# A change to a kernel

A Trainium2 kernel in raw Bass. Each change is traced through the code before it is run; then its result is given, and at the end why.

## The inputs

From the reference program:

~~~python
kernel_name = 'mk_dlrm_tower_d1_rec_r8_d1bef4'
~~~

The reference program's inputs, by name, type and shape:

~~~text
dense_ctx: float32 [2048, 16]
ids: int32 [2048, 26]
tbl_0: float32 [1250, 32]
tbl_1: float32 [1250, 32]
tbl_2: float32 [125000, 32]
tbl_3: float32 [125000, 32]
tbl_4: float32 [1000, 32]
tbl_5: float32 [1250, 32]
tbl_6: float32 [1250, 32]
tbl_7: float32 [1000, 32]
tbl_8: float32 [1250, 32]
tbl_9: float32 [1000, 32]
tbl_10: float32 [1250, 32]
tbl_11: float32 [12500, 32]
tbl_12: float32 [1250, 32]
tbl_13: float32 [12500, 32]
tbl_14: float32 [1250, 32]
tbl_15: float32 [125000, 32]
tbl_16: float32 [1250, 32]
tbl_17: float32 [1250, 32]
tbl_18: float32 [1250, 32]
tbl_19: float32 [1000, 32]
tbl_20: float32 [125000, 32]
tbl_21: float32 [12500, 32]
tbl_22: float32 [125000, 32]
tbl_23: float32 [12500, 32]
tbl_24: float32 [1000, 32]
tbl_25: float32 [1250, 32]
W_top1: float32 [272, 512]
b_top1: float32 [512]
W_top2: float32 [512, 256]
b_top2: float32 [256]
W_top3: float32 [256, 1]
L0_rec_W1: float32 [128, 26, 26]
L0_rec_b1: float32 [128]
L0_rec_W2: float32 [128, 128, 26]
L0_rec_b2: float32 [128]
~~~

## The kernel

This version passes the check below. Parts that the changes do not touch are left out, as marked.

~~~python
from contextlib import ExitStack
import concourse.bass as bass
from concourse import mybir
fp32 = mybir.dt.float32
int32 = mybir.dt.int32
bf16 = mybir.dt.bfloat16
fp32r = mybir.dt.float32r
ALU = mybir.AluOpType
ACT = mybir.ActivationFunctionType
NP = 128
B, F, K = 2048, 26, 32
H = 128
ND = 16
N1, N2 = 512, 256
TILES = B // NP
Q = NP // K
GROUPS = NP // Q
HALF = GROUPS // 2
UNIT = 2
UNITS = GROUPS // UNIT
BANK = 512
HF = F // 2
def tri(r):
    return r * (r + 1) // 2
NPAIR = tri(HF)
CONST = NPAIR
FIELD0 = 96
ROWS = FIELD0 + HF
ONE = F
TS = F + 1
GAP = CONST + 1
DEEP = NP - GAP
PIECES = [(7, 0, DEEP, 0, 0, 6), (11, DEEP, 2 * DEEP, 6, 0, 2),
          (10, DEEP, tri(11), 8, 0, 1), (2, 0, tri(3), 8, 30, 1),
          (9, DEEP, tri(10), 9, 0, 1), (4, 0, tri(5), 9, 19, 1),
          (8, DEEP, tri(9), 10, 0, 1), (5, 0, tri(6), 10, 9, 1), (11, 2 * DEEP, tri(12), 10, 30, 1),
          (6, 0, tri(7), 11, 0, 1), (1, 0, tri(2), 11, 28, 1), (0, 0, tri(1), 11, 31, 1),
          (12, 2 * DEEP, tri(13), 12, 0, 1), (3, 0, tri(4), 12, 19, 1)]
ROWS_OF = [GAP + max(at + hi - lo for _, lo, hi, slot, at, count in PIECES if slot <= nu < slot + count) for nu in range(HF)]
CROSS_GAP, CROSS_OWN = 2, HF - 4
CROSS_AT = [GAP, CONST]
CROSS_ROWS = CROSS_OWN * HF
V_ONE, V_CROSS, V_OTHER = 0, 2, 3
NV = V_OTHER + 2 * HF
PARTS = 3
SHORTS = 10
PER_BANK = 5
PACED = 11
def short_fields(rows):
    return sorted(range(F), key=lambda f: rows[f])[:SHORTS]
def build(nc, dense_ctx, ids, short_ids, tables, W_top1, b_top1, W_top2, b_top2, W_top3, W1, b1, W2, b2, out):
    ctx = ExitStack()
    with ctx:
        def sb(name, shape, dt=fp32):
            return ctx.enter_context(nc.sbuf_tensor(name, shape, dt))
        def sem(name):
            return ctx.enter_context(nc.semaphore(name))
        SHORT = short_fields([table.shape[0] for table in tables])
        short_rows_of = [tables[f].shape[0] for f in SHORT]
        SIZES = sorted(set(short_rows_of))
        CHUNK = max(n for n in range(1, NP + 1) if all(size % n == 0 for size in SIZES))
        CHUNKS = [size // CHUNK for size in SIZES]
        OF_SIZE = [[o for o in range(SHORTS) if short_rows_of[o] == size] for size in SIZES]
        FIRST_CHUNK = [sum(rows // CHUNK for rows in short_rows_of[:o]) for o in range(SHORTS + 1)]
        ALL_CHUNKS = FIRST_CHUNK[SHORTS]
        assert all(short_rows_of[o] <= short_rows_of[o + 1] for o in range(SHORTS - 1))
        BY_CHUNK = [min(o for o in range(SHORTS) if short_rows_of[o] > c * CHUNK) for c in range(CHUNKS[-1])]
        ONEHOT_AT = [sum(SHORTS - BY_CHUNK[d] for d in range(c)) for c in range(CHUNKS[-1] + 1)]
        BY_FIELD = sorted(SHORT)
        ROW_PARTS = [BY_FIELD[j:j + PER_BANK] for j in range(0, SHORTS, PER_BANK)]
        idx = sb("idx", [NP, TILES * F], int32)
        emb = [sb(f"emb{n}", [NP, F * K]) for n in range(2)]
        embT = [sb(f"embT{n}", [NP, GROUPS, F]) for n in range(2)]
        diag = sb("diag", [NP, GROUPS, Q, F + 1])
        PAIRS_SIZE, SPARE = 2 * HALF * 2 * ROWS, HF + 3
        work = sb("work", [NP, PAIRS_SIZE + SPARE * NP])
        pairs = work[:, 0:PAIRS_SIZE].rearrange("p (n g c x) -> p n g c x", n=2, g=HALF, c=2)
        spare = work[:, PAIRS_SIZE:PAIRS_SIZE + SPARE * NP].rearrange("p (s b) -> p s b", s=SPARE)
        crosses = spare[:, HF + 1:HF + 3, :]
        t_area = sb("t_area", [NP, 2 * 2 * TS * NP])
        tsum = t_area[:, :].rearrange("p (n s b) -> p n s b", n=2, s=2 * TS)
        v = sb("v", [NP, NV, H])
        ident = sb("ident", [NP, NP])
        top1_hi, top1_lo = (sb(f"top1_{part}", [NP, 2, N1], fp32r) for part in ("hi", "lo"))
        top1d = sb("top1d", [3 * K, N1 + N2], fp32r)
        top2_hi, top2_lo = (sb(f"top2_{part}", [NP, N1 // NP, N2], fp32r) for part in ("hi", "lo"))
        top3 = sb("top3", [NP, N2])
        b2k = sb("b2k", [NP, 1])
        denseT = sb("denseT", [3 * K, B], fp32r)
        z_hi, z_lo = (sb(f"z_{part}", [NP, 2, 2, NP], fp32r) for part in ("hi", "lo"))
        h1_hi, h1_lo = (sb(f"h1_{part}", [NP, N1], fp32r) for part in ("hi", "lo"))
        y = sb("y", [NP, TILES])
        zero = sb("zero", [NP, 1])
# ... lines 94 to 99 left out
        T_SIZE = 2 * TS * NP
        cut = [0, 0]
        def part_of_tsum(n, size):
            cut[n] += size
            assert cut[n] <= T_SIZE
            return t_area[:, n * T_SIZE + cut[n] - size:n * T_SIZE + cut[n]]
        w2raw = part_of_tsum(0, H * F).rearrange("p (i m) -> p i m", m=F)
        w1raw = part_of_tsum(0, F * F).rearrange("p (r c) -> p r c", c=F)
        MOVED = HF * F * HF
        moved = [area[:, 0:MOVED].rearrange("p (x y z) -> p x y z", x=HF, y=F) for area in (work, t_area)]
        assert MOVED <= PAIRS_SIZE and MOVED + HF * NP <= T_SIZE
        staged = [t_area[:, MOVED:MOVED + HF * NP].rearrange("p (m h) -> p m h", h=H), spare[:, 0:HF, :]]
        w2T = part_of_tsum(1, F * H).rearrange("p (m h) -> p m h", h=H)
        w1p = part_of_tsum(1, 2 * (NPAIR + 1)).rearrange("p (c x) -> p c x", c=2)
        w1s = [part_of_tsum(1, F * HF).rearrange("p (y z) -> p y z", y=F) for c in range(2)]
        onehot_words = onehot_area[:, :].bitcast(fp32)
        chunks_of = [len(of) * chunks for of, chunks in zip(OF_SIZE, CHUNKS)]
        table_at = [F * NPAIR + sum(chunks_of[:size]) * K for size in range(len(SIZES) + 1)]
        raw_tables = [onehot_words[0:CHUNK, lo:hi].rearrange("p (c k) -> p c k", k=K) for lo, hi in zip(table_at, table_at[1:])]
        assert len(SIZES) == 2 and table_at[-1] <= ALL_CHUNKS * NP // 2
        extra = [onehot_words[:, 0:F * NPAIR].rearrange("p (y x) -> p y x", y=F),
                 part_of_tsum(1, F * NPAIR).rearrange("p (y x) -> p y x", y=F)]
        dense_raw = part_of_tsum(1, TILES * ND).rearrange("p (t c) -> p t c", c=ND)
        dense = v[:, 0:TILES * 3 * K // H, :].rearrange("p s h -> p (s h)").rearrange("p (t c) -> p t c", c=3 * K)
        TOP_AT = TILES * 3 * K // H
        top_raw = v[0:3 * K, TOP_AT:TOP_AT + (N1 + N2) // H, :].rearrange("p s h -> p (s h)")
        ONES_AT = TOP_AT + (N1 + N2) // H
        ones_cross = v[:, ONES_AT:ONES_AT + 2, :]
        assert ONES_AT + 2 <= NV
        top1_raw, top2_raw = (spare[:, 8 * n:8 * n + 8, :].rearrange("p s b -> p (s b)").rearrange("p (a x) -> p a x", a=a)
                              for n, a in enumerate((2, N1 // NP)))
        last_h1_hi, last_h1_lo = (part[:, :, :, :].rearrange("p a n b -> p (a n b)") for part in (z_hi, z_lo))
        psum = ctx.enter_context(nc.psum_tensor("psum", [NP, 8, BANK], fp32))
        T_BANKS = 3
        z_ps = psum[:, 3, :]
        def h2_ps(t):
            return psum[:, 7 if isinstance(t, int) and t == TILES - 1 else 6, 0:N2]
        h1_ps = psum[:, 4:6, :].rearrange("p c (a n b) -> p (c a) n b", n=2, b=NP)
        def h1_parts(t):
            if isinstance(t, int) and t == TILES - 1:
                return last_h1_hi, last_h1_lo
            return h1_hi[:, :], h1_lo[:, :]
        def rows_ps(part):
            return psum[:, 7 - part, 0:PER_BANK * PARTS * K]
# ... lines 144 to 157 left out
        dve_own = sem("dve_own")
        sym_ready = sem("sym_ready")
        prep_full = sem("prep_full")
        prep_out = sem("prep_out")
        extra_ready = sem("extra_ready")
        consts_ready = sem("consts_ready")
        embT_ready, diag_ready = sem("embT_ready"), sem("diag_ready")
        pairs_ready = sem("pairs_ready")
        v_moved = [sem(f"v_moved{c}") for c in range(2)]
        packed = [sem(f"packed{n}") for n in range(2)]
        ones_ready = sem("ones_ready")
        t_full, t_out = sem("t_full"), sem("t_out")
        z_full, z_out = sem("z_full"), sem("z_out")
        h1_full, h1_out = sem("h1_full"), sem("h1_out")
        top1_in, top1_ready = sem("top1_in"), sem("top1_ready")
        top2_in, top2_ready = sem("top2_in"), sem("top2_ready")
        z_lo_ready, h1_lo_ready = sem("z_lo_ready"), sem("h1_lo_ready")
        h2_full, y_ready = sem("h2_full"), sem("y_ready")
        stored = sem("stored")
        def rows_in(i, n, c):
            later = sum(f // HF == c for f in range(F) if f not in SHORT)
            return 16 * (later * i + (HF if n == 0 else later))
        w2T_jobs = [range(m, min(m + 4, F)) for m in range(0, F, 4)]
        v_jobs = [([("one", c, 0, CROSS_AT[c] + CROSS_GAP * HF) for c in range(2)] + [("cross", 0, 0, CROSS_ROWS)],
                   [(c, 1, CROSS_AT[c] + CROSS_GAP * HF, v[:, V_ONE + c:V_ONE + c + 1, :]) for c in range(2)]
                   + [(2, 1, CROSS_ROWS, v[:, V_CROSS:V_CROSS + 1, :])])]
        JOBS_W1 = len(v_jobs)
        def other_jobs(c):
            jobs = []
            for lo in range(0, HF, 4):
                hi = min(lo + 4, HF)
                slot = V_OTHER + HF * c + lo
                jobs.append(([("other", c, nu, GAP) for nu in range(lo, hi)], [(0, hi - lo, GAP, v[:, slot:slot + hi - lo, :])]))
            return jobs
        def own_jobs(c):
            jobs = []
            for lo in range(0, HF, 4):
                mus = range(lo, min(lo + 4, HF))
                jobs.append(([("own", c, mu, tri(mu + 1)) for mu in mus],
                             [(mu - lo, 1, tri(mu + 1), staged[c][:, mu:mu + 1, :]) for mu in mus]))
            return jobs
        v_jobs += own_jobs(0) + other_jobs(0) + own_jobs(1) + other_jobs(1)
        JOBS_OWN = len(own_jobs(0))
        DENSE_JOBS = TILES * NP // BANK
        AFTER_W2T = DENSE_JOBS + len(w2T_jobs)
        AFTER_MOVED = AFTER_W2T + F
        AFTER_V0 = AFTER_MOVED + (JOBS_W1 + len(v_jobs)) // 2
        AFTER_V1 = AFTER_V0 + (len(v_jobs) - JOBS_W1) // 4
        PREPS = AFTER_MOVED + len(v_jobs)
        def prep_bank(n):
            return psum[:, 4 + n % 4, :]
        block = ctx.enter_context(nc.Block())
        @block.sync
        def _(eng):
            def load_ids_all(t):
                src = short_ids[:, bass.ts(t, NP)].rearrange("(o j) b -> o j b", o=1)
                eng.dma_start(ids_all[:, :, :], src.broadcast_to([CHUNK, SHORTS, NP])).then_inc(ids_in, 16)
            by_quadrant = ids.rearrange("(g q t) f -> q g (t f)", g=GROUPS, q=Q)
            for q in range(Q):
                eng.dma_start(idx[K * q:K * q + K, :], by_quadrant[q]).then_inc(idx_in, 16)
            eng.dma_start(dense_raw.rearrange("p t c -> p (t c)"), dense_ctx.rearrange("(p t) c -> p (t c)", p=NP))\
                .then_inc(dense_in, 16)
            eng.dma_start(w1raw.rearrange("p r c -> p (r c)"), W1.rearrange("h r c -> h (r c)")).then_inc(w1_in, 16)
            eng.dma_start(w2raw.rearrange("p i m -> p (i m)"), W2.rearrange("h i m -> h (i m)")).then_inc(w2_in, 16)
            eng.wait_ge(top_zero, 1)
            for at in (0, K, 2 * K):
                eng.dma_start(top_raw[at:at + ND, 0:N1], W_top1[2 * H:2 * H + ND, :]).then_inc(top_in, 16)
                eng.dma_start(top_raw[at + ND:at + ND + 1, N1:N1 + N2], b_top2.rearrange("(o n) -> o n", o=1)).then_inc(top_in, 16)
                eng.dma_start(top_raw[at + ND:at + ND + 1, 0:N1], b_top1.rearrange("(o n) -> o n", o=1)).then_inc(top_in, 16)
            for c in range(2):
                eng.dma_start(w1p[:, c, NPAIR:NPAIR + 1], b1.rearrange("(h o) -> h o", o=1)).then_inc(b1_in, 16)
            eng.dma_start(b2k[:, :], b2.rearrange("(h o) -> h o", o=1)).then_inc(b2_in, 16)
            for size, of in enumerate(OF_SIZE):
                for j, o in enumerate(of):
                    n = CHUNKS[size]
                    eng.dma_start(raw_tables[size][:, j * n:(j + 1) * n, :].rearrange("p c k -> p (c k)"),
                                  tables[SHORT[o]].rearrange("(p c) k -> p (c k)", c=n)).then_inc(short_in[size], 16)
            eng.dma_start(top1_raw, W_top1[0:2 * H, :].rearrange("(a p) n -> p a n", p=NP)).then_inc(top1_in, 16)
            eng.dma_start(top2_raw, W_top2.rearrange("(a p) n -> p a n", p=NP)).then_inc(top2_in, 16)
            load_ids_all(1)
            eng.dma_start(top3[:, :], W_top3.rearrange("n o -> o n").broadcast_to([NP, N2])).then_inc(top3_in, 16)
            for c in range(2):
                eng.wait_ge(prep_out, AFTER_V1 if c else AFTER_MOVED + JOBS_W1 + JOBS_OWN)
                for mu, lo, hi, slot, at, count in PIECES:
                    dst = V_OTHER + HF * c + slot
                    eng.dma_start(v[GAP + at:GAP + at + hi - lo, dst:dst + count, :],
                                  staged[c][lo:hi, mu:mu + count, :]).then_inc(v_moved[c], 16)
            def pack(t):
                n = t % 2
                eng.wait_ge(t_out, UNITS * (t + 1))
                for mu, lo, hi, slot, at, count in PIECES:
                    for c in range(2):
                        src, dst = c * TS + c * HF + mu, c * TS + (1 - c) * HF + slot
                        eng.dma_start(tsum[GAP + at:GAP + at + hi - lo, n, dst:dst + count, :],
                                      tsum[lo:hi, n, src:src + count, :]).then_inc(packed[n], 16)
                for j in range(HF):
                    src = tsum[FIELD0:ROWS, n, TS + HF + j, :]
                    if j < 2 * CROSS_GAP:
                        c, at = j // CROSS_GAP, CROSS_AT[j // CROSS_GAP] + HF * (j % CROSS_GAP)
                        eng.dma_start(tsum[at:at + HF, n, c * TS + ONE, :], src).then_inc(packed[n], 16)
                    else:
                        at = HF * (j - 2 * CROSS_GAP)
                        eng.dma_start(crosses[at:at + HF, n, :], src).then_inc(packed[n], 16)
            for t in range(1, TILES + 1):
                if t + 1 < TILES:
                    eng.wait_ge(left_ready, t)
                    load_ids_all(t + 1)
                pack(t - 1)
            eng.wait_ge(y_ready, TILES)
            eng.dma_start(out.rearrange("(p t) o -> p (t o)", p=NP), y[:, :]).then_inc(stored, 16)
            eng.wait_ge(stored, 16)
        PACK_MOVES = 2 * len(PIECES) + HF
        LOADS_TOP = 9
        @block.gpsimd
        def _(eng):
            eng.memset(ident[:, :], 0.0).then_inc(ident_zero, 1)
            eng.wait_ge(ident_zero, 1)
            eng.affine_select(out=ident[:, :], in_=ident[:, :], compare_op=ALU.not_equal, fill=1.0, base=0,
                              pattern=[[-1, NP]], channel_multiplier=1).then_inc(ident_ready, 1)
            for size, n in enumerate(CHUNKS):
                eng.iota(first_row_int[:, size:size + 1], pattern=[[0, 1]], base=0, channel_multiplier=n).then_inc(rows_known, 1)
            def gather(t, paced_by, marks):
                n = t % 2
                fields = [f for f in range(F) if f not in SHORT or isinstance(t, int) and t == 0]
                for j, f in enumerate(fields):
                    mark = marks(j)
                    if mark > 0 and (j == 0 or mark > marks(j - 1)):
                        eng.wait_ge(paced_by, mark)
                        eng.nop(nofuse=True)
                    eng.indirect_dma_start(
                        emb[n][:, f * K:(f + 1) * K], None, tables[f],
                        bass.IndirectOffsetOnAxis(ap=idx[:, t * F + f:t * F + f + 1], axis=0),
                    ).then_inc(gathered[n][f // HF], 16)
            eng.wait_ge(idx_in, 16 * Q)
            eng.nop(nofuse=True)
            gather(0, prep_full, lambda j: 0)
            gather(1, prep_full, lambda j: AFTER_W2T + HF + 2 * j)
            for t in range(2, TILES):
                eng.wait_ge(embT_ready, 2 * (t - 1))
                gather(t, t_full, lambda j, done=UNITS * (t - 2): done + 1 + min(j, PACED) * UNITS // PACED if j < PACED else 0)
        @block.vector
        def _(eng):
            own = 0
            nc.vector.memset(zero[:, :], 0.0).then_inc(zero_ready, 1)
            nc.vector.memset(top_raw[:, :], 0.0).then_inc(top_zero, 1)
            nc.vector.memset(dense, 1.0).then_inc(dve_own, 1)
            own += 1
            eng.wait_ge(dve_own, own)
            whole = dense[:, :, 2 * K:3 * K]
            eng.wait_ge(dense_in, 16)
            nc.vector.tensor_copy(dense[:, :, 2 * K:2 * K + ND], dense_raw).then_inc(dve_own, 1)
            own += 1
            eng.wait_ge(dve_own, own)
            nc.vector.tensor_copy(dense[:, :, 0:K].bitcast(fp32r), whole)
            nc.vector.tensor_copy(dense[:, :, K:2 * K].bitcast(fp32r), whole).then_inc(dve_own, 1)
            own += 1
            eng.wait_ge(dve_own, own)
            nc.vector.tensor_tensor(whole, whole, dense[:, :, 0:K], ALU.subtract).then_inc(dense_ready, 1)
            eng.wait_ge(w1_in, 16)
            diagonal = w1raw.rearrange("p r c -> p (r c)")[:, 0:F * F:F + 1]
            nc.vector.tensor_scalar(diagonal, diagonal, 0.5, None, ALU.mult).then_inc(dve_own, 1)
            own += 1
            eng.wait_ge(dve_own, own)
            w1t = w1raw.rearrange("p r c -> p c r")
            for c in range(2):
# ... lines 323 to 336 left out
            def make_onehot(t):
                eng.wait_ge(ids_in, 16 * t)
                for size, of in enumerate(OF_SIZE):
                    mine = slice(of[0], of[-1] + 1)
                    last = nc.vector.tensor_scalar(ids_left[:, mine, :], ids_all[:, mine, :],
                                                   first_row[0:CHUNK, size:size + 1], None, ALU.subtract)
                last.then_inc(left_ready, 1)
                eng.wait_ge(left_ready, t)
                for c in range(CHUNKS[-1]):
                    last = nc.vector.tensor_scalar(onehot[:, ONEHOT_AT[c]:ONEHOT_AT[c + 1], :], ids_left[:, BY_CHUNK[c]:SHORTS, :],
                                                   float(c), None, ALU.is_equal)
                last.then_inc(onehot_ready, 1)
            def make_rows(t, n):
                for part, fields in enumerate(ROW_PARTS):
                    eng.wait_ge(rows_full, 2 * (t - 1) + part + 1)
                    of_field = rows_ps(part).rearrange("p (j a k) -> p j k a", a=PARTS, k=K)
                    runs = [j for j, f in enumerate(fields) if j == 0 or fields[j - 1] != f - 1] + [PER_BANK]
                    for lo, hi in zip(runs, runs[1:]):
                        last = nc.vector.tensor_reduce(
                            emb[n][:, fields[lo] * K:(fields[lo] + hi - lo) * K].rearrange("p (j k) -> p j k", k=K),
                            of_field[:, lo:hi], mybir.AxisListType.X, ALU.add)
                last.then_inc(rows_ready, 1)
            eng.wait_ge(rows_known, len(SIZES))
            nc.vector.tensor_copy(first_row[:, :], first_row_int[:, :])
            def split_tables(size, own):
                raw, of = raw_tables[size], OF_SIZE[size]
                eng.wait_ge(short_in[size], 16 * len(of))
                mine = slice(FIRST_CHUNK[of[0]], FIRST_CHUNK[of[-1] + 1])
                for part in range(PARTS):
                    nc.vector.tensor_copy(table_parts[:, mine, part, :], raw).then_inc(dve_own, 1)
                    own += 1
                    eng.wait_ge(dve_own, own)
                    if part + 1 < PARTS:
                        nc.vector.tensor_tensor(raw, raw, table_parts[:, mine, part, :], ALU.subtract).then_inc(dve_own, 1)
                        own += 1
                        eng.wait_ge(dve_own, own)
                return own
            eng.wait_ge(top_in, 16 * LOADS_TOP)
            nc.vector.tensor_copy(top1d[:, :], top_raw[:, :]).then_inc(dve_own, 1)
            own += 1
            eng.wait_ge(dve_own, own)
            nc.vector.tensor_tensor(top1d[K:2 * K, :], top_raw[K:2 * K, :], top1d[K:2 * K, :].bitcast(fp32), ALU.subtract)
            eng.wait_ge(prep_full, DENSE_JOBS)
            eng.wait_ge(b2_in, 16)
            nc.vector.tensor_scalar(b2k[:, :], b2k[:, :], float(K), None, ALU.mult).then_inc(consts_ready, 1)
            eng.wait_ge(b1_in, 32)
            for c in range(2):
                first = HF + CROSS_GAP * c
                nc.vector.tensor_copy(ones_cross[:, c, 0:CROSS_AT[c]], w1p[:, c, 0:CROSS_AT[c]])
                last = nc.vector.tensor_copy(ones_cross[:, c, CROSS_AT[c]:CROSS_AT[c] + CROSS_GAP * HF],
                                             w1s[0][:, first:first + CROSS_GAP, :].rearrange("p y z -> p (y z)"))
            last.then_inc(ones_ready, 1)
            own = split_tables(0, own)
            for c in range(2):
                eng.wait_ge(prep_out, AFTER_W2T + HF * (c + 1))
                for x in range(HF):
                    halves = moved[c][:, x, x:F, x]
                    last = nc.vector.tensor_scalar(halves, halves, 0.5, None, ALU.mult)
                last.then_inc(dve_own, 1)
                own += 1
                eng.wait_ge(dve_own, own)
                by_x = moved[c].rearrange("p x y z -> p y z x")
                for r in range(HF):
# ... lines 400 to 406 left out
                if c == 0:
                    eng.wait_ge(top1_in, 16)
                    nc.vector.tensor_copy(top1_hi[:, :, :], top1_raw).then_inc(dve_own, 1)
                    own += 1
                    eng.wait_ge(dve_own, own)
                    nc.vector.tensor_tensor(top1_lo[:, :, :], top1_raw, top1_hi[:, :, :].bitcast(fp32), ALU.subtract)\
                        .then_inc(top1_ready, 1)
                    eng.wait_ge(top2_in, 16)
                    nc.vector.tensor_copy(top2_hi[:, :, :], top2_raw).then_inc(dve_own, 1)
                    own += 1
                    eng.wait_ge(dve_own, own)
                    nc.vector.tensor_tensor(top2_lo[:, :, :], top2_raw, top2_hi[:, :, :].bitcast(fp32), ALU.subtract)\
                        .then_inc(top2_ready, 1)
            eng.wait_ge(extra_ready, 2)
            nc.vector.memset(pairs[:, :, :, 0, CONST:ROWS], 1.0)
            nc.vector.memset(pairs[:, :, :, 1, CONST:FIELD0], 1.0)
            def z_low(t, n):
                eng.wait_ge(z_out, t + 1)
                nc.vector.tensor_tensor(z_lo[:, 0, n, :], z_ps[:, 0:NP], z_hi[:, 0, n, :].bitcast(fp32), ALU.subtract)
                nc.vector.scalar_tensor_tensor(z_lo[:, 1, n, :], z_ps[:, NP:2 * NP], b2k[:, 0:1],
                                               z_hi[:, 1, n, :].bitcast(fp32), ALU.add, ALU.subtract)\
                    .then_inc(z_lo_ready, 1)
            def h1_low(t, n):
                hi, lo = h1_parts(t)
                eng.wait_ge(h1_out, t + 1)
                nc.vector.scalar_tensor_tensor(lo.rearrange("p (a b) -> p a b", b=NP), h1_ps[:, :, n, :], 0.0,
                                               hi.bitcast(fp32).rearrange("p (a b) -> p a b", b=NP),
                                               ALU.max, ALU.subtract).then_inc(h1_lo_ready, 1)
            def make_y(t):
                eng.wait_ge(h2_full, t + 1)
                nc.vector.scalar_tensor_tensor(h2_ps(t), h2_ps(t), 0.0, top3[:, :], ALU.max, ALU.mult,
                                               accum_out=y[:, bass.ds(t, 1)]).then_inc(y_ready, 1)
            def transposes(t, i, n):
                e = embT[n][:, :, :]
                for c in range(2):
                    eng.wait_ge(gathered[n][c], rows_in(i, n, c))
                    if c == 0 and not (isinstance(t, int) and t < 2):
                        eng.wait_ge(diag_ready, 2 * t - 2)
                    nc.vector.transpose(e[:, :, c * HF:(c + 1) * HF].rearrange("p g m -> p m g"),
                                        emb[n][:, c * HF * K:(c + 1) * HF * K].rearrange("p (m k) -> p m k", k=K))\
                        .then_inc(embT_ready, 1)
                eng.wait_ge(embT_ready, 2 * t + 2)
            def make_pairs(t, n):
                e = embT[n][:, :, :]
                halves = e.rearrange("p g (c r) -> p g c r", c=2)
                for half in range(2):
                    if not (isinstance(t, int) and t < 1):
                        eng.wait_ge(t_full, UNITS * t - UNITS + (UNITS // 2) * (half + 1))
                    g = slice(HALF * half, HALF * half + HALF)
                    nc.vector.tensor_copy(pairs[:, half, :, 1, FIELD0:ROWS], e[:, g, 0:HF])
                    for r in range(HF):
                        last = nc.vector.tensor_tensor(pairs[:, half, :, :, tri(r):tri(r) + r + 1], halves[:, g, :, 0:r + 1],
                                                       halves[:, g, :, r:r + 1].broadcast_to([NP, HALF, 2, r + 1]), ALU.mult)
                    last.then_inc(pairs_ready, 1)
# ... lines 461 to 476 left out
            own = split_tables(1, own)
            eng.wait_ge(prep_full, AFTER_V0)
            make_onehot(1)
            eng.wait_ge(top3_in, 16)
# ... lines 481 to 495 left out
                make_y(t)
        @block.scalar
        def _(eng):
            eng.wait_ge(zero_ready, 1)
            nc.scalar.copy(diag[:, :, :, :].rearrange("p g q m -> p (g q m)"),
                           zero[:, :].broadcast_to([NP, GROUPS * Q * (F + 1)])).then_inc(diag_zero, 1)
            for n in range(DENSE_JOBS):
                eng.wait_ge(prep_full, n + 1)
                nc.scalar.copy(denseT[:, BANK * n:BANK * n + BANK], prep_bank(n)[0:3 * K, :]).then_inc(prep_out, 1)
            for n, ms in enumerate(w2T_jobs, DENSE_JOBS):
                eng.wait_ge(prep_full, n + 1)
                nc.scalar.copy(w2T[:, ms[0]:ms[-1] + 1, :].rearrange("p m h -> p (m h)"),
                               prep_bank(n)[:, 0:len(ms) * H]).then_inc(prep_out, 1)
            for x in range(F):
                n = AFTER_W2T + x
                eng.wait_ge(prep_full, n + 1)
                nc.scalar.copy(moved[x // HF][:, x % HF, x % HF:F, :].rearrange("p y z -> p (y z)"),
                               prep_bank(n)[:, 0:(F - x % HF) * HF]).then_inc(prep_out, 1)
            def v_out(lo, hi):
                for n in range(lo, hi):
                    eng.wait_ge(prep_full, n + 1)
                    for a, count, rows, dst in v_jobs[n - AFTER_MOVED][1]:
                        last = nc.scalar.copy(dst[0:rows], prep_bank(n)[0:rows, a * H:(a + count) * H].rearrange("p (s h) -> p s h", h=H))
                    last.then_inc(prep_out, 1)
            def fill_diag(t, n, half, quadrants=range(Q)):
                eng.wait_ge(embT_ready, 2 * t + 2)
                if not (isinstance(t, int) and t < 1):
                    eng.wait_ge(t_full, UNITS * t - UNITS + (UNITS // 2) * (half + 1))
                g = slice(HALF * half, HALF * half + HALF)
                for q in quadrants:
                    part = slice(K * q, K * q + K)
                    last = nc.scalar.copy(diag[part, g, q, 0:F],
                                          embT[n][part, g, :])
                if Q - 1 in quadrants:
                    last.then_inc(diag_ready, 1)
            def unit_out(t, n, u):
                if u == 0 and isinstance(t, int) and t == 0:
                    eng.wait_ge(extra_ready, 2)
                    eng.wait_ge(v_moved[0], 16 * len(PIECES))
                if u == 0 and not (isinstance(t, int) and t < 2):
                    eng.wait_ge(z_full, t - 1)
                eng.wait_ge(t_full, UNITS * t + u + 1)
                columns = UNIT * Q
                src = psum[0:ROWS, u % T_BANKS, 0:columns * 2 * TS].rearrange("p (b s) -> p s b", b=columns)
                dst = tsum[0:ROWS, n, :, columns * u:columns * u + columns]
                nc.scalar.copy(dst, src).then_inc(t_out, 1)
            def z_move(t, i, n):
                if not (isinstance(i, int) and i < 1):
                    eng.wait_ge(h1_full, i)
                eng.wait_ge(z_full, t + 1)
                nc.scalar.copy(z_hi[:, 0, n, :], z_ps[:, 0:NP])
                nc.scalar.activation(z_hi[:, 1, n, :], z_ps[:, NP:2 * NP], ACT.Identity, bias=b2k[:, 0:1]).then_inc(z_out, 1)
            def h1_move(t, i, n):
                hi, _ = h1_parts(t)
                if isinstance(t, int) and t == TILES - 1:
                    eng.wait_ge(h1_lo_ready, t)
                elif not (isinstance(t, int) and t < 1):
                    eng.wait_ge(h2_full, t)
                eng.wait_ge(h1_full, i + 1)
                nc.scalar.activation(hi.rearrange("p (a b) -> p a b", b=NP), h1_ps[:, :, n, :],
                                     ACT.Relu).then_inc(h1_out, 1)
            def step(t, i, n):
                known = isinstance(t, int)
                if not known or t < TILES:
                    for u in range(UNITS // 2):
                        unit_out(t, n, u)
                if not known or 3 <= t < TILES:
                    h1_move(t - 3, i - 2 + n, 1 - n)
                if not known or t < TILES:
                    for u in range(UNITS // 2, UNITS):
                        unit_out(t, n, u)
                if known and t == 0:
                    v_out(AFTER_V1, PREPS)
                if not known or t < TILES - 1:
                    for half in range(2):
                        fill_diag(t + 1, 1 - n, half)
                if known and t == TILES - 1:
                    h1_move(t - 2, i - 1, 1)
                if not known or t >= 1:
                    z_move(t - 1, i - 1 + n, 1 - n)
            eng.wait_ge(consts_ready, 1)
            v_out(AFTER_MOVED, AFTER_MOVED + JOBS_W1)
            v_out(AFTER_MOVED + JOBS_W1, AFTER_MOVED + JOBS_W1 + JOBS_OWN)
            v_out(AFTER_MOVED + JOBS_W1 + JOBS_OWN, AFTER_V0)
            for half in range(2):
                fill_diag(0, 0, half)
            eng.wait_ge(top1_ready, 1)
            eng.wait_ge(top2_ready, 1)
            v_out(AFTER_V0, AFTER_V1)
            for t in range(6):
                step(t, t // 2, t % 2)
            with eng.Fori(3, TILES // 2 - 1) as i:
                for n in range(2):
                    step(2 * i + n, i, n)
# ... lines 590 to 594 left out
        def _(eng):
            def free_bank(n):
                if n >= 4:
                    eng.wait_ge(prep_out, n - 3)
            eng.wait_ge(ident_ready, 1)
            eng.wait_ge(dense_ready, 1)
            for n in range(DENSE_JOBS):
                for a in range(BANK // NP):
                    last = nc.tensor.transpose(prep_bank(n)[0:3 * K, a * NP:(a + 1) * NP], dense[:, n * (BANK // NP) + a, :],
                                               ident[:, :])
                last.then_inc(prep_full, 1)
            eng.wait_ge(w2_in, 16)
            for n, ms in enumerate(w2T_jobs, DENSE_JOBS):
                free_bank(n)
                for a, m in enumerate(ms):
                    last = nc.tensor.transpose(prep_bank(n)[:, a * H:(a + 1) * H], w2raw[:, :, m], ident[:, :])
                last.then_inc(prep_full, 1)
            eng.wait_ge(sym_ready, 1)
            for x in range(F):
                n = AFTER_W2T + x
                eng.wait_ge(prep_out, max(n - 3, DENSE_JOBS + x // 4 + 1))
                nc.tensor.matmul(prep_bank(n)[:, 0:(F - x % HF) * HF], w2T[:, x, :],
                                 w1s[x // HF][:, x % HF:F, :].rearrange("p y z -> p (y z)"),
                                 start=True, stop=True).then_inc(prep_full, 1)
            def make_v(lo, hi):
                for n in range(lo, hi):
                    columns, _ = v_jobs[n - AFTER_MOVED]
                    free_bank(n)
                    if n == AFTER_MOVED + JOBS_W1:
                        eng.wait_ge(extra_ready, 1)
                    if n == AFTER_V0:
                        eng.wait_ge(extra_ready, 2)
                    for a, (what, c, third, rows) in enumerate(columns):
                        dst = prep_bank(n)[0:rows, a * H:(a + 1) * H]
                        if what == "one":
                            last = nc.tensor.matmul(dst, ones_cross[:, c, 0:rows], ident[:, :], start=True, stop=True)
                        elif what == "cross":
                            last_pairs = w1s[c][:, HF + 2 * CROSS_GAP:F, :].rearrange("p y z -> p (y z)")
                            last = nc.tensor.matmul(dst, last_pairs, ident[:, :], start=True, stop=True)
                        else:
                            y_local = third + HF * (what == "other")
                            m = HF * c + third if what == "own" else HF * (1 - c) + third
                            nc.tensor.matmul(dst, w1p[:, c, 0:rows], w2T[:, m, :], start=True, stop=False)
                            pr = min(rows, NPAIR)
                            last = nc.tensor.matmul(prep_bank(n)[0:pr, a * H:(a + 1) * H], extra[c][:, y_local, 0:pr],
                                                    ident[:, :], start=False, stop=True)
                    last.then_inc(prep_full, 1)
            def t_units(t, n, half):
                eng.wait_ge(pairs_ready, 2 * t + half + 1)
                eng.wait_ge(diag_ready, 2 * t + half + 1)
                for u in range(half * UNITS // 2, (half + 1) * UNITS // 2):
# ... lines 646 to 650 left out
                    if not (isinstance(t, int) and UNITS * t + before < 0):
                        eng.wait_ge(t_out, UNITS * t + before + 1)
                    for j in range(UNIT):
                        g = UNIT * u + j
# ... lines 655 to 661 left out
            def cin(t, i, n):
                eng.wait_ge(packed[n], 16 * PACK_MOVES * (i + 1))
                if isinstance(t, int) and t == 0:
                    for c in range(2):
                        eng.wait_ge(v_moved[c], 16 * len(PIECES))
                    eng.wait_ge(prep_out, PREPS)
                else:
                    eng.wait_ge(z_lo_ready, t)
                terms = [(V_ONE + c, tsum[:, n, c * TS + ONE, :], CROSS_AT[c] + CROSS_GAP * HF) for c in range(2)]
                terms.append((V_CROSS, crosses[:, n, :], CROSS_ROWS))
                for a, (s, src, rows) in enumerate(terms):
                    nc.tensor.matmul(z_ps[:, 0:NP], v[0:rows, s, :], src[0:rows],
                                     start=(a == 0), stop=(a == len(terms) - 1))
                terms = [(V_OTHER + HF * c + nu, tsum[:, n, c * TS + (1 - c) * HF + nu, :], ROWS_OF[nu])
                         for c in range(2) for nu in range(HF)]
                for a, (s, src, rows) in enumerate(terms):
                    last = nc.tensor.matmul(z_ps[:, NP:2 * NP], v[0:rows, s, :], src[0:rows],
                                            start=(a == 0), stop=(a == len(terms) - 1))
                last.then_inc(z_full, 1)
            def short_rows(t, part):
                eng.wait_ge(onehot_ready, t)
                if isinstance(t, int) and t == 1:
                    eng.wait_ge(prep_out, PREPS)
                else:
                    eng.wait_ge(rows_ready, t - 1)
                    if part == 1 and not (isinstance(t, int) and t < 5):
# ... lines 688 to 697 left out
            def layer1(i):
                if isinstance(i, int) and i == 0:
                    eng.wait_ge(top1_ready, 1)
                else:
                    eng.wait_ge(h1_lo_ready, 2 * i)
# ... lines 703 to 714 left out
            def layer2(t, n):
                hi, lo = h1_parts(t)
                eng.wait_ge(h1_out, t + 1)
                if isinstance(t, int) and t == 0:
                    eng.wait_ge(top2_ready, 1)
                elif isinstance(t, int) and t == TILES - 1:
                    eng.wait_ge(rows_ready, TILES - 1)
# ... lines 722 to 734 left out
            def step(t, i, n):
                known = isinstance(t, int)
                if not known or t < TILES:
                    t_units(t, n, 0)
                if n == 1 and (not known or t >= 3):
                    layer1(i - 1)
                if not known or t < TILES:
                    t_units(t, n, 1)
                if not known or 3 <= t < TILES:
                    layer2(t - 3, 1 - n)
                if not known or t >= 2:
                    cin(t - 1, i - 1 + n, 1 - n)
# ... lines 747 to 766 left out
def kernel(**inputs):
# ... lines 768 to 772 left out
    def dram(name):
        a = np.ascontiguousarray(inputs[name])
        arrays[f"in_{name}"] = a
        return nc.dram_tensor(f"in_{name}", a.shape, mybir.dt.from_np(a.dtype), kind="ExternalInput").ap()
    out = nc.dram_tensor("out_y", (B, 1), fp32, kind="ExternalOutput").ap()
    rows = [inputs[f"tbl_{f}"].shape[0] for f in range(F)]
# ... lines 779 to 786 left out
~~~

## The check

Each version is built for the chip and then run in the instruction-level simulator with its race detector on. The run must end, and the outputs must be finite and agree with the reference within bounds. A version can fail by a data race, a semaphore race, a deadlock, NaN or inf, wrong values, a read of memory that it has not written, or a refusal by the build. The simulator fills memory that was never written with NaN and refuses most reads of bytes that still belong to an earlier tile.

## Change 1, to the kernel above

~~~diff
--- before.py
+++ after.py
@@ -30,17 +30,14 @@
 TS = F + 1
 GAP = CONST + 1
 DEEP = NP - GAP
-PIECES = [(7, 0, DEEP, 0, 0, 6), (11, DEEP, 2 * DEEP, 6, 0, 2),
-          (10, DEEP, tri(11), 8, 0, 1), (2, 0, tri(3), 8, 30, 1),
-          (9, DEEP, tri(10), 9, 0, 1), (4, 0, tri(5), 9, 19, 1),
-          (8, DEEP, tri(9), 10, 0, 1), (5, 0, tri(6), 10, 9, 1), (11, 2 * DEEP, tri(12), 10, 30, 1),
-          (6, 0, tri(7), 11, 0, 1), (1, 0, tri(2), 11, 28, 1), (0, 0, tri(1), 11, 31, 1),
-          (12, 2 * DEEP, tri(13), 12, 0, 1), (3, 0, tri(4), 12, 19, 1)]
+PIECES = [(7, 0, DEEP, 0, 0, 6), (11, DEEP, 2 * DEEP, 6, 0, 2), (8, DEEP, tri(11), 8, 0, 3), (0, 0, tri(3), 8, tri(11) - DEEP, 3),
+          (11, 2 * DEEP, CONST, 11, 0, 2), (3, 0, tri(5), 11, CONST - 2 * DEEP, 2)]
 ROWS_OF = [GAP + max(at + hi - lo for _, lo, hi, slot, at, count in PIECES if slot <= nu < slot + count) for nu in range(HF)]
-CROSS_GAP, CROSS_OWN = 2, HF - 4
-CROSS_AT = [GAP, CONST]
-CROSS_ROWS = CROSS_OWN * HF
-V_ONE, V_CROSS, V_OTHER = 0, 2, 3
+LOOSE = (5, 6)
+CROSS = [(0, 3), (2, 5), (5, 8), (8, 11), (11, 13)]
+CROSSES = 3
+V_ONE, V_CROSS, V_LOOSE = 0, 2, 2 + CROSSES
+V_OTHER = V_LOOSE + 1
 NV = V_OTHER + 2 * HF
 PARTS = 3
 SHORTS = 10
@@ -72,11 +69,11 @@
         emb = [sb(f"emb{n}", [NP, F * K]) for n in range(2)]
         embT = [sb(f"embT{n}", [NP, GROUPS, F]) for n in range(2)]
         diag = sb("diag", [NP, GROUPS, Q, F + 1])
-        PAIRS_SIZE, SPARE = 2 * HALF * 2 * ROWS, HF + 3
+        PAIRS_SIZE, SPARE = 2 * HALF * 2 * ROWS, HF + 2 * (CROSSES + 1)
         work = sb("work", [NP, PAIRS_SIZE + SPARE * NP])
         pairs = work[:, 0:PAIRS_SIZE].rearrange("p (n g c x) -> p n g c x", n=2, g=HALF, c=2)
         spare = work[:, PAIRS_SIZE:PAIRS_SIZE + SPARE * NP].rearrange("p (s b) -> p s b", s=SPARE)
-        crosses = spare[:, HF + 1:HF + 3, :]
+        loose = spare[:, HF:SPARE, :].rearrange("p (n s) b -> p n s b", n=2)
         t_area = sb("t_area", [NP, 2 * 2 * TS * NP])
         tsum = t_area[:, :].rearrange("p (n s b) -> p n s b", n=2, s=2 * TS)
         v = sb("v", [NP, NV, H])
@@ -124,8 +121,8 @@
         TOP_AT = TILES * 3 * K // H
         top_raw = v[0:3 * K, TOP_AT:TOP_AT + (N1 + N2) // H, :].rearrange("p s h -> p (s h)")
         ONES_AT = TOP_AT + (N1 + N2) // H
-        ones_cross = v[:, ONES_AT:ONES_AT + 2, :]
-        assert ONES_AT + 2 <= NV
+        first_layer = v[:, ONES_AT:ONES_AT + 2 + CROSSES, :]
+        assert ONES_AT + 2 + CROSSES <= NV
         top1_raw, top2_raw = (spare[:, 8 * n:8 * n + 8, :].rearrange("p s b -> p (s b)").rearrange("p (a x) -> p a x", a=a)
                               for n, a in enumerate((2, N1 // NP)))
         last_h1_hi, last_h1_lo = (part[:, :, :, :].rearrange("p a n b -> p (a n b)") for part in (z_hi, z_lo))
@@ -166,6 +163,8 @@
         v_moved = [sem(f"v_moved{c}") for c in range(2)]
         packed = [sem(f"packed{n}") for n in range(2)]
         ones_ready = sem("ones_ready")
+        loose_zero, loose_ready = sem("loose_zero"), sem("loose_ready")
+        staged_zero = sem("staged_zero")
         t_full, t_out = sem("t_full"), sem("t_out")
         z_full, z_out = sem("z_full"), sem("z_out")
         h1_full, h1_out = sem("h1_full"), sem("h1_out")
@@ -178,23 +177,29 @@
             later = sum(f // HF == c for f in range(F) if f not in SHORT)
             return 16 * (later * i + (HF if n == 0 else later))
         w2T_jobs = [range(m, min(m + 4, F)) for m in range(0, F, 4)]
-        v_jobs = [([("one", c, 0, CROSS_AT[c] + CROSS_GAP * HF) for c in range(2)] + [("cross", 0, 0, CROSS_ROWS)],
-                   [(c, 1, CROSS_AT[c] + CROSS_GAP * HF, v[:, V_ONE + c:V_ONE + c + 1, :]) for c in range(2)]
-                   + [(2, 1, CROSS_ROWS, v[:, V_CROSS:V_CROSS + 1, :])])]
+        v_jobs = [([("first", 0, s, NP) for s in range(4)], [(0, 4, 0, NP, v[:, 0:4, :])]),
+                  ([("first", 0, 4, NP)], [(0, 1, 0, NP, v[:, 4:5, :])])]
         JOBS_W1 = len(v_jobs)
         def other_jobs(c):
             jobs = []
             for lo in range(0, HF, 4):
                 hi = min(lo + 4, HF)
                 slot = V_OTHER + HF * c + lo
-                jobs.append(([("other", c, nu, GAP) for nu in range(lo, hi)], [(0, hi - lo, GAP, v[:, slot:slot + hi - lo, :])]))
+                jobs.append(([("other", c, nu, GAP) for nu in range(lo, hi)], [(0, hi - lo, 0, GAP, v[:, slot:slot + hi - lo, :])]))
             return jobs
         def own_jobs(c):
             jobs = []
             for lo in range(0, HF, 4):
                 mus = range(lo, min(lo + 4, HF))
-                jobs.append(([("own", c, mu, tri(mu + 1)) for mu in mus],
-                             [(mu - lo, 1, tri(mu + 1), staged[c][:, mu:mu + 1, :]) for mu in mus]))
+                moves = []
+                for mu in mus:
+                    rows = tri(mu + 1)
+                    if mu in LOOSE:
+                        at = K * (len(LOOSE) * c + LOOSE.index(mu))
+                        moves.append((mu - lo, 1, 0, rows, v[at:at + rows, V_LOOSE:V_LOOSE + 1, :]))
+                    else:
+                        moves.append((mu - lo, 1, 0, rows, staged[c][0:rows, mu:mu + 1, :]))
+                jobs.append(([("own", c, mu, tri(mu + 1)) for mu in mus], moves))
             return jobs
         v_jobs += own_jobs(0) + other_jobs(0) + own_jobs(1) + other_jobs(1)
         JOBS_OWN = len(own_jobs(0))
@@ -250,14 +255,6 @@
                         src, dst = c * TS + c * HF + mu, c * TS + (1 - c) * HF + slot
                         eng.dma_start(tsum[GAP + at:GAP + at + hi - lo, n, dst:dst + count, :],
                                       tsum[lo:hi, n, src:src + count, :]).then_inc(packed[n], 16)
-                for j in range(HF):
-                    src = tsum[FIELD0:ROWS, n, TS + HF + j, :]
-                    if j < 2 * CROSS_GAP:
-                        c, at = j // CROSS_GAP, CROSS_AT[j // CROSS_GAP] + HF * (j % CROSS_GAP)
-                        eng.dma_start(tsum[at:at + HF, n, c * TS + ONE, :], src).then_inc(packed[n], 16)
-                    else:
-                        at = HF * (j - 2 * CROSS_GAP)
-                        eng.dma_start(crosses[at:at + HF, n, :], src).then_inc(packed[n], 16)
             for t in range(1, TILES + 1):
                 if t + 1 < TILES:
                     eng.wait_ge(left_ready, t)
@@ -266,7 +263,7 @@
             eng.wait_ge(y_ready, TILES)
             eng.dma_start(out.rearrange("(p t) o -> p (t o)", p=NP), y[:, :]).then_inc(stored, 16)
             eng.wait_ge(stored, 16)
-        PACK_MOVES = 2 * len(PIECES) + HF
+        PACK_MOVES = 2 * len(PIECES)
         LOADS_TOP = 9
         @block.gpsimd
         def _(eng):
@@ -380,11 +377,18 @@
             eng.wait_ge(b2_in, 16)
             nc.vector.tensor_scalar(b2k[:, :], b2k[:, :], float(K), None, ALU.mult).then_inc(consts_ready, 1)
             eng.wait_ge(b1_in, 32)
+            eng.wait_ge(prep_full, DENSE_JOBS)
+            nc.vector.memset(first_layer[:, :, :], 0.0).then_inc(dve_own, 1)
+            own += 1
+            eng.wait_ge(dve_own, own)
             for c in range(2):
-                first = HF + CROSS_GAP * c
-                nc.vector.tensor_copy(ones_cross[:, c, 0:CROSS_AT[c]], w1p[:, c, 0:CROSS_AT[c]])
-                last = nc.vector.tensor_copy(ones_cross[:, c, CROSS_AT[c]:CROSS_AT[c] + CROSS_GAP * HF],
-                                             w1s[0][:, first:first + CROSS_GAP, :].rearrange("p y z -> p (y z)"))
+                nc.vector.tensor_copy(first_layer[:, c, 0:GAP - c], w1p[:, c, 0:GAP - c])
+            for j, (lo, hi) in enumerate(CROSS):
+                if j == 0:
+                    last = nc.vector.tensor_copy(first_layer[:, 0:2, FIELD0:FIELD0 + HF], w1s[0][:, HF:HF + 2, :])
+                else:
+                    at = K * (j - 1)
+                    last = nc.vector.tensor_copy(first_layer[:, 2:2 + hi - lo, at:at + HF], w1s[0][:, HF + lo:HF + hi, :])
             last.then_inc(ones_ready, 1)
             own = split_tables(0, own)
             for c in range(2):
@@ -420,6 +424,9 @@
             eng.wait_ge(extra_ready, 2)
             nc.vector.memset(pairs[:, :, :, 0, CONST:ROWS], 1.0)
             nc.vector.memset(pairs[:, :, :, 1, CONST:FIELD0], 1.0)
+            eng.wait_ge(top1_ready, 1)
+            eng.wait_ge(top2_ready, 1)
+            nc.vector.memset(spare[:, :, :], 0.0).then_inc(loose_zero, 1)
             def z_low(t, n):
                 eng.wait_ge(z_out, t + 1)
                 nc.vector.tensor_tensor(z_lo[:, 0, n, :], z_ps[:, 0:NP], z_hi[:, 0, n, :].bitcast(fp32), ALU.subtract)
@@ -499,6 +506,7 @@
             eng.wait_ge(zero_ready, 1)
             nc.scalar.copy(diag[:, :, :, :].rearrange("p g q m -> p (g q m)"),
                            zero[:, :].broadcast_to([NP, GROUPS * Q * (F + 1)])).then_inc(diag_zero, 1)
+            nc.scalar.copy(staged[0].rearrange("p m h -> p (m h)"), zero[:, :].broadcast_to([NP, HF * H]))
             for n in range(DENSE_JOBS):
                 eng.wait_ge(prep_full, n + 1)
                 nc.scalar.copy(denseT[:, BANK * n:BANK * n + BANK], prep_bank(n)[0:3 * K, :]).then_inc(prep_out, 1)
@@ -514,9 +522,24 @@
             def v_out(lo, hi):
                 for n in range(lo, hi):
                     eng.wait_ge(prep_full, n + 1)
-                    for a, count, rows, dst in v_jobs[n - AFTER_MOVED][1]:
-                        last = nc.scalar.copy(dst[0:rows], prep_bank(n)[0:rows, a * H:(a + count) * H].rearrange("p (s h) -> p s h", h=H))
+                    for a, count, row, rows, dst in v_jobs[n - AFTER_MOVED][1]:
+                        last = nc.scalar.copy(dst[0:rows], prep_bank(n)[row:row + rows, a * H:(a + count) * H].rearrange("p (s h) -> p s h", h=H))
                     last.then_inc(prep_out, 1)
+            def loose_out(t, n):
+                into = loose[:, n]
+                eng.wait_ge(t_out, UNITS * t + UNITS)
+                for j, (lo, hi) in enumerate(CROSS):
+                    src = tsum[FIELD0:ROWS, n, TS + HF + lo:TS + HF + hi, :]
+                    if j == 0:
+                        for c in range(2):
+                            nc.scalar.copy(tsum[FIELD0:ROWS, n, c * TS + ONE, :], src[:, c, :])
+                    else:
+                        nc.scalar.copy(into[K * (j - 1):K * (j - 1) + HF, 0:hi - lo, :], src)
+                for c in range(2):
+                    for a, mu in enumerate(LOOSE):
+                        at, rows = K * (len(LOOSE) * c + a), tri(mu + 1)
+                        last = nc.scalar.copy(into[at:at + rows, CROSSES, :], tsum[0:rows, n, c * TS + c * HF + mu, :])
+                last.then_inc(loose_ready, 1)
             def fill_diag(t, n, half, quadrants=range(Q)):
                 eng.wait_ge(embT_ready, 2 * t + 2)
                 if not (isinstance(t, int) and t < 1):
@@ -569,6 +592,8 @@
                 if not known or t < TILES - 1:
                     for half in range(2):
                         fill_diag(t + 1, 1 - n, half)
+                if not known or t < TILES:
+                    loose_out(t, n)
                 if known and t == TILES - 1:
                     h1_move(t - 2, i - 1, 1)
                 if not known or t >= 1:
@@ -579,8 +604,7 @@
             v_out(AFTER_MOVED + JOBS_W1 + JOBS_OWN, AFTER_V0)
             for half in range(2):
                 fill_diag(0, 0, half)
-            eng.wait_ge(top1_ready, 1)
-            eng.wait_ge(top2_ready, 1)
+            eng.wait_ge(loose_zero, 1)
             v_out(AFTER_V0, AFTER_V1)
             for t in range(6):
                 step(t, t // 2, t % 2)
@@ -626,11 +650,8 @@
                         eng.wait_ge(extra_ready, 2)
                     for a, (what, c, third, rows) in enumerate(columns):
                         dst = prep_bank(n)[0:rows, a * H:(a + 1) * H]
-                        if what == "one":
-                            last = nc.tensor.matmul(dst, ones_cross[:, c, 0:rows], ident[:, :], start=True, stop=True)
-                        elif what == "cross":
-                            last_pairs = w1s[c][:, HF + 2 * CROSS_GAP:F, :].rearrange("p y z -> p (y z)")
-                            last = nc.tensor.matmul(dst, last_pairs, ident[:, :], start=True, stop=True)
+                        if what == "first":
+                            last = nc.tensor.matmul(dst, first_layer[:, third, :], ident[:, :], start=True, stop=True)
                         else:
                             y_local = third + HF * (what == "other")
                             m = HF * c + third if what == "own" else HF * (1 - c) + third
@@ -667,13 +688,14 @@
                     eng.wait_ge(prep_out, PREPS)
                 else:
                     eng.wait_ge(z_lo_ready, t)
-                terms = [(V_ONE + c, tsum[:, n, c * TS + ONE, :], CROSS_AT[c] + CROSS_GAP * HF) for c in range(2)]
-                terms.append((V_CROSS, crosses[:, n, :], CROSS_ROWS))
+                eng.wait_ge(loose_ready, t + 1)
+                terms = [(V_ONE + c, tsum[:, n, c * TS + ONE, :], ROWS) for c in range(2)]
+                terms += [(V_CROSS + s, loose[:, n, s, :], NP) for s in range(CROSSES)]
                 for a, (s, src, rows) in enumerate(terms):
                     nc.tensor.matmul(z_ps[:, 0:NP], v[0:rows, s, :], src[0:rows],
                                      start=(a == 0), stop=(a == len(terms) - 1))
                 terms = [(V_OTHER + HF * c + nu, tsum[:, n, c * TS + (1 - c) * HF + nu, :], ROWS_OF[nu])
-                         for c in range(2) for nu in range(HF)]
+                         for c in range(2) for nu in range(HF)] + [(V_LOOSE, loose[:, n, CROSSES, :], NP)]
                 for a, (s, src, rows) in enumerate(terms):
                     last = nc.tensor.matmul(z_ps[:, NP:2 * NP], v[0:rows, s, :], src[0:rows],
                                             start=(a == 0), stop=(a == len(terms) - 1))
~~~

### Trace

1. Diff, in order.
- PIECES: 14 entries become 6. CROSS_* constants go; LOOSE, CROSS, CROSSES=3, V_LOOSE=5, V_OTHER=6, NV=32 arrive.
- SPARE 16 → 21; `crosses` becomes `loose` = spare[13:21] as (n=2, s=4).
- `ones_cross` (2 slots) becomes `first_layer` (5 slots of v).
- Semaphores loose_zero, loose_ready, staged_zero.
- v_jobs: two "first" jobs replace one; moves gain a `row` field; mus 5, 6 go to v[:, 5].
- pack loses the HF cross DMAs; PACK_MOVES 41 → 12.
- Vector: memset and fill of first_layer, memset of spare.
- Scalar: zeroing of staged[0], new loose_out, loose_zero wait replacing the top1/top2 waits.
- Tensor: "first" matmuls; cin terms and its loose_ready wait.

2. PIECES. HF=13, CONST=91, GAP=92, DEEP=36. Mus 7..12 rows 0:36 go to slots 0..5, rows 92:128. Mus 11, 12 rows 36:72 go to slots 6, 7. Mus 8..10 rows 36:66 go to slots 8..10, rows 92:122; mus 0..2 rows 0:6 to the same slots, rows 122:128. Mus 11, 12 rows 72:91 go to slots 11, 12, rows 92:111; mus 3, 4 rows 0:15 to rows 111:126. Needed lengths tri(mu+1) are 1, 3, 6, 10, 15 for mus 0..4, then 36, 45, 55, 66, 78, 91 for 7..12: all covered once. Mus 5, 6 (21, 28 rows) are the loose ones. ROWS_OF is 128 for slots 0..10 and 126 for 11, 12; every row 92 up to that is written by a DMA in both v and tsum.

3. Some pieces copy more rows than the mu owns (mu 0: 6 rows, 1 real). Does the weight copy read unwritten or nonzero bytes of staged? staged[0] is t_area words 4394..6058. The scalar engine zeroes it first, before `v_out` writes `staged[c][0:rows, ...]`. w2raw and w1raw occupy 0..4004, moved[1] 0..4394, and part 1 starts at 6912, so nothing printed disturbs the zeros. The zeroing and the later copies share the scalar queue, which the Trainium skill's PSUM page calls strict FIFO, with many waited instructions between. The sync DMA waits prep_out, raised later on that queue. Excess rows therefore carry weight zero.

4. staged[1] is spare[0:13], zeroed by `nc.vector.memset(spare[:, :, :], 0.0).then_inc(loose_zero, 1)`. spare[0:16] held top1_raw and top2_raw; the memset follows waits on top1_ready and top2_ready, raised by the last readers on Vector. Scalar waits loose_zero before `v_out(AFTER_V0, AFTER_V1)`, which writes own(1). The removed scalar waits are thus implied.

5. Job counts. v_jobs = 2+4·4 = 18. AFTER_MOVED = 4+7+26 = 37. AFTER_V0 = 37+20//2 = 47, that is 2+8 jobs; AFTER_V1 = 47+16//4 = 51, after own(1); PREPS = 55. The DMA for c=0 waits 37+2+4 = 43, after own(0). Gather(1) paces to at most 24+30 = 54, below 55. Banks are 4+n%4 under free_bank, and cin(0) and short_rows wait PREPS. Counts agree.

6. first_layer = v slots 18..22; dense is 0..11, top_raw 12..17; 23 ≤ 32. Does anything overwrite it early? other(0) writes slots 6..18, so it touches slot 18, but in job 46, after the "first" matmuls in PE order and behind prep_full. The c=0 v_moved DMAs reach slot 18 rows 92: after prep_out 43. top_raw readers precede consts_ready, which scalar waits. Safe.

7. first_layer contents. The memset is waited through dve_own. c=0 takes w1p 0:92 including the bias, c=1 0:91, as the removed CROSS_AT lengths 92 and 91 did. Crosses 0, 1 sit at columns 96:109 of slots 0, 1; 2..4 at 0, 5..7 at 32, 8..10 at 64, 11..12 at 96 of slots 2.. . The rest is zero. The matmul against ident turns columns into rows, and scalar places them in v[:,0:4] and v[:,4:5]. The ones_ready wait on Tensor is in left-out lines; ones_ready is still raised by the final copy.

8. loose_out placement. CROSS[0]=(0,3) is read for src[:,0] and src[:,1] into tsum[96:109, ONE] of c=0, 1. (2,5) goes to into[0:13,0:3], (5,8) to 32, (8,11) to 64, (11,13) to into[96:109,0:2]. This matches the weights. The V_ONE terms use 109 rows; rows 92..95 (91 too for c=1) have zero weights over finite tsum. Row starts 0/32/64/96 with at most 28 rows stay within a quadrant; scalar reads and writes SBUF.

9. V_LOOSE: weights at rows 0:21, 32:60, 64:85, 96:124. The gaps keep old dense values in v slot 5; are these NaN? `nc.vector.memset(dense, 1.0)` filled slots 0..11 fully and later writes were finite. loose's gap rows are zero from the spare memset, so the products are zero. tsum source rows match tri(6), tri(7).

10. Ordering of loose_out. It waits `t_out` ≥ 16t+16, so its tsum reads and ONE writes follow unit_out's writes. pack touches only own rows below 91 as reads and the other slots as writes, never ONE or loose. Reuse: loose_out(t) overwrites what cin(t-2) reads; unit_out(t), u=0, earlier on the same queue, waits z_full ≥ t-1, exactly cin(t-2). For t=0, 1 there is no earlier reader.

11. Is there a cycle? z_move(t-1) needs cin(t-1), which needs loose_ready t, raised at scalar step t-1. At t=16, loose_out(15) already ran in step 15. Step 0 raises 1 and cin(0) waits 1. packed[n] gets 12·16 per tile and cin waits 192(i+1). During preparation, loose_zero needs extra_ready 2, which needs moved copies up to prep_out 37, earlier on scalar. fill_diag(0) waits embT_ready; the calls are in left-out lines, but nothing new on Vector before them waits for a later scalar action. No cycle appears.

12. Does cin see everything? Its loose_ready wait carries the scalar copies and, through loose_zero, the memset. v[:, 5] for c=1 is covered by PREPS. The `stop` flag lies on the added last term.

13. Space: SPARE adds 2560 bytes per partition and v 1536, 4096 in all. Several allocations are left out, so the total cannot be formed; some risk remains.

14. Forecast: no fault follows from the printed lines. The riskiest new access is loose_out overwriting loose[n] and the ONE rows while cin(t-2) may read them; `eng.wait_ge(z_full, t - 1)` in unit_out closes it. A pass is expected, the unseen space total being the main doubt.

Verdict before the run: it passes the check (chance of passing: 82 in 100).

### Result

The version passed the check.

## Why change 1 passed

A near version failed with a data race:

~~~text
RaceCondition: Single-core race (core 0)
READ(t_area) without proper synchronization with prior op WRITE(t_area) which is Activation instruction #131, but this READ is only synchronized with Activation instructions through #130.
Prior Instruction I-2518 : ACT TensorCopy wait:S[t_full]>=30 out=[dt.float32@t_area_set+7016:[[13824, 109], [128, 54], [1, 8]]] in=[dt.float32@psum_set+512:[[4096, 109], [1, 54], [54, 8]]]  update:S[t_out]++1
Current Instruction I-2535 : ACT TensorCopy out=[dt.float32@t_area_set+1337344:[[13824, 13], [1, 128]]] in=[dt.float32@t_area_set+1339136:[[13824, 13], [1, 128]]] 
~~~

From that version to this one:

~~~diff
--- before.py
+++ after.py
@@ -528,4 +528,5 @@
             def loose_out(t, n):
                 into = loose[:, n]
+                eng.wait_ge(t_out, UNITS * t + UNITS)
                 for j, (lo, hi) in enumerate(CROSS):
                     src = tsum[FIELD0:ROWS, n, TS + HF + lo:TS + HF + hi, :]
~~~

The fragile place is `loose_out`: the Activation engine reads `tsum` bytes that `unit_out` wrote on that same engine. `eng.wait_ge(t_out, UNITS * t + UNITS)` orders them, because every `unit_out` copy ends in `.then_inc(t_out, 1)`. With UNITS = 16, tile 1 waits for 32.

The near version differs only by lacking that line. In its message, I-2518 waits `t_full>=30`, which is t=1, u=13. Its output offset 7016 is 6912 + 8·13. I-2535 reads offset 1339136 = 96·13824 + 6912 + 40·128: partition 96, buffer 1, slot TS + HF = 40. It writes slot 26, `ONE`. So it is tile 1's first copy in `loose_out`, c = 0. It is synchronized only through instruction #130, while the write is #131.

The rule is in the message: an earlier place on the Activation queue does not order a read after a write. The Trainium skill's VectorE page agrees for a related case, a ScalarE accumulator output read stale as the next op's `scale`.

Reuse is kept by `eng.wait_ge(z_full, t - 1)` in `unit_out`, and the consumer by `eng.wait_ge(loose_ready, t + 1)` in `cin`.

On a chip. No chip run of this version is shown, and a pass in the simulator leaves that open.

The trace in hindsight. The forecast was right. Step 10 decided it: "It waits t_out ≥ 16t+16" is the line whose absence raced in the near version. The step did not say that queue order alone would be too little. Step 3 leans on strict FIFO, which by itself does not order the zeroing; the later `prep_out` and `prep_full` waits across engines do. Steps 7 and 11 rested partly on left-out lines: Tensor's wait on ones_ready and Vector's calls around the embT_ready increments. The pass settles, for the checker, step 13's space doubt (2560 + 1536 = 4096 bytes) and step 11's cycle question.

To carry over. When transfers done by DMA become Activation copies of data that Activation itself just wrote, check for a semaphore wait covering the last of those writes, since queue position does not order the read.
